# A change to a kernel

A Trainium2 kernel in Tile. Each change is traced through the code before it is run; then its result is given, and at the end why.

## The inputs

From the reference program:

~~~python
kernel_name = 'mk_conv_preact_d4_conv_nchw192_2e6538'
~~~

The reference program's inputs, by name, type and shape:

~~~text
x: float32 [32, 192, 56, 56]
L0_conv_Wqkv: float32 [192, 576]
L0_conv_bqkv: float32 [576]
L0_conv_proj_w: float32 [192, 192]
L0_conv_proj_b: float32 [192]
L0_conv_dwc_w: float32 [192, 1, 3, 3]
L0_conv_dwc_b: float32 [192]
L0_conv_an_bias: float32 [6, 49, 7, 7]
L0_conv_na_bias: float32 [6, 49, 7, 7]
L0_conv_ah_bias: float32 [1, 6, 49, 56, 1]
L0_conv_aw_bias: float32 [1, 6, 49, 1, 56]
L0_conv_ha_bias: float32 [1, 6, 56, 1, 49]
L0_conv_wa_bias: float32 [1, 6, 1, 56, 49]
L1_conv_Wk: float32 [192, 192]
L1_conv_Wv: float32 [192, 192]
L1_conv_Wr: float32 [192, 192]
L1_conv_Wo: float32 [192, 192]
L1_conv_ln_g: float32 [192]
L1_conv_ln_b: float32 [192]
L1_conv_w_decay: float32 [192]
L1_conv_u: float32 [192]
L2_conv_offset: float32 [48, 2]
L3_conv_z: float32 [1, 32, 55, 55]
L3_conv_W1: float32 [64, 32]
L3_conv_b1: float32 [64]
L3_conv_f1: float32 [1, 64, 1, 1]
L3_conv_W2: float32 [64, 64]
L3_conv_b2: float32 [64]
L3_conv_f2: float32 [1, 64, 1, 1]
L3_conv_W3: float32 [192, 64]
L3_conv_deltas: float32 [1, 192, 1, 1]
L3_conv_shift: float32 [1, 192, 1, 1]
L3_conv_bias: float32 [1, 192, 1, 1]
L3_conv_distance_map: float32 [1, 1, 55, 55]
~~~

## The kernel

This version passes the check below. Parts that the changes do not touch are left out, as marked.

~~~python
import math
from contextlib import ExitStack
import numpy as np
import concourse.bass as bass
import concourse.tile as tile
from concourse import mybir
from concourse._compat import with_exitstack
F32 = mybir.dt.float32
I32 = mybir.dt.int32
AF = mybir.ActivationFunctionType
ALU = mybir.AluOpType
AX = mybir.AxisListType
# ... lines 13 to 16 left out
S = 56
# ... lines 18 to 28 left out
POOL = 7
PAIR = 2 * AG
HA = HEADS * AG
GROUP = C // 32
GN_EPS = 1e-5
LN_EPS = 1e-5
KRON = POOL * POOL
WIDTHS = (16, 16, 16, 8)
# ... lines 37 to 41 left out
KH = KS // 2
PERIOD = 83
NF = PERIOD // 2 + 1
BANK = 512
def _resize_matrix():
    at = (np.arange(S) + 0.5) * POOL / S - 0.5
    w = np.maximum(0.0, 1.0 - np.abs(at[:, None] - np.arange(POOL)[None, :]))
    return w / w.sum(1, keepdims=True)
def _constants():
# ... lines 51 to 62 left out
    same = np.kron(np.eye(C // GROUP), np.ones((GROUP, GROUP))) / GROUP
    two = [same[:, 0:128], np.concatenate([same[:, 128:C], same[:, 128:C]], 1)]
    norm4 = np.zeros((128, 2, 2, 128))
    for t in range(2):
        norm4[:, 0, t] = two[t][0:128]
        norm4[0:64, 1, t] = norm4[64:128, 1, t] = 0.5 * two[t][128:C]
# ... lines 69 to 71 left out
    return {
        "spread": spread,
        "norm4": norm4.reshape(128, 4, 128),
# ... lines 75 to 80 left out
        "mean": np.full((T, T), 1.0 / C),
# ... lines 82 to 84 left out
def _spectral_constants():
# ... lines 86 to 97 left out
    back = 2 * np.pi / PERIOD * np.outer(u, p + KH)
    cos, sin = np.cos(back), np.sin(back)
# ... lines 100 to 107 left out
    same = np.arange(2 * R)[:, None] // R == np.arange(2 * R)[None, :] // R
# ... lines 109 to 129 left out
class _Norm:
    def __init__(self, nc, pool, psum, group, tag):
        self.nc, self.pool, self.psum, self.group, self.tag = nc, pool, psum, group, tag
    def tile(self, name, shape):
        return self.pool.tile(shape, F32, name=name, tag=f"gn_{name}", bufs=2)
    def __call__(self, st):
        nc = self.nc
        mv = self.tile("mv", [T, 2, 2])
        for t in range(2):
            nc.vector.bn_aggr(mv[:, t, :], st[:, t].rearrange("p a b -> p (a b)"))
        ps = self.psum.tile([T, BANK], F32, name="gn_ps", tag=self.tag)
        nc.tensor.matmul(ps[:, 0:2], self.group, mv[:, :, 0], start=True, stop=True)
        mean = self.tile("mean", [T, 2])
        nc.vector.tensor_copy(mean, ps[:, 0:2])
        d = self.tile("d", [T, 2])
        nc.vector.tensor_tensor(d, mv[:, :, 0], mean, ALU.subtract)
        nc.vector.tensor_tensor(d, d, d, ALU.mult)
        nc.vector.tensor_tensor(d, d, mv[:, :, 1], ALU.add)
        ps2 = self.psum.tile([T, BANK], F32, name="gn_ps2", tag=self.tag)
        nc.tensor.matmul(ps2[:, 0:2], self.group, d, start=True, stop=True)
        rs = self.tile("rs", [T, 2])
        nc.vector.tensor_scalar(rs, ps2[:, 0:2], GN_EPS, None, ALU.add)
        nc.scalar.activation(rs, rs, AF.Ln)
        nc.scalar.activation(rs, rs, AF.Exp, scale=-0.5)
        nb = self.tile("nb", [T, 2])
        nc.vector.scalar_tensor_tensor(nb, mean, -1.0, rs, ALU.mult, ALU.mult)
        return mean, rs, nb
@with_exitstack
def make_filter(ctx: ExitStack, tc: tile.TileContext, a, consts, filt, spectra):
    nc = tc.nc
    cp = ctx.enter_context(tc.tile_pool(name="f_c", bufs=1))
    wp = ctx.enter_context(tc.tile_pool(name="f_w", bufs=2))
# ... lines 162 to 194 left out
    def sine(ps, b, f):
# ... lines 196 to 200 left out
        nc.vector.tensor_scalar(m, m, BIG, None, ALU.subtract)
# ... lines 202 to 221 left out
    for t in range(2):
        decay = wp.tile([T, P2], F32, name="decay", tag="decay")
        nc.scalar.activation(decay, dist, AF.Exp, scale=nd[:, t : t + 1])
# ... lines 225 to 234 left out
    NI, PR = 16, 2 * (S + 1)
# ... lines 236 to 240 left out
    def psum():
        return pp.tile([128, BANK], F32, name="ps", tag="ps")
    for c0 in range(0, C, 2 * NI):
# ... lines 244 to 250 left out
        _rows_to_spectra(nc, psum, t, f1, y, NI // 2)
        g = wp.tile([84, 2 * NI, 2, 42], F32, name="g", tag="g")
        for i0, m in _batches(NI):
            for i in range(2):
                ps = psum()
# ... lines 256 to 263 left out
def attention(ctx: ExitStack, tc: tile.TileContext, a, k, x1):
# ... lines 265 to 267 left out
    xp = ctx.enter_context(tc.tile_pool(name="a_x", bufs=2))
    wp = ctx.enter_context(tc.tile_pool(name="a_w", bufs=2))
    sp = ctx.enter_context(tc.tile_pool(name="a_s", bufs=2))
    pp = ctx.enter_context(tc.tile_pool(name="a_p", bufs=4, space=PSUM))
    mm = nc.tensor.matmul
# ... lines 273 to 275 left out
    def psum():
        return pp.tile([128, 2, BANK], F32, name="ps", tag="ps")
# ... lines 278 to 280 left out
            nc.sync.dma_start(out=to(t), in_=ap)
        return t
    def all_of(t):
        return t
    pairs = _Pairs(nc, cp)
    qkv, qkvb = a["L0_conv_Wqkv"], a["L0_conv_bqkv"]
    def taking(name, col):
        return (
            const(f"{name}_a", [128, C], (all_of, qkv[0:128, col : col + C])),
            const(
                f"{name}_c",
                [65, C],
                (lambda t: t[0:64], qkv[128:C, col : col + C]),
                (lambda t: t[64:65], qkvb[col : col + C].unsqueeze(0)),
            ),
        )
    def giving(name, row):
        w = a["L0_conv_WqkvT"]
        return (
            const(f"{name}_a", [128, C + 1], (all_of, w[row : row + 128])),
            const(f"{name}_c", [64, C + 1], (all_of, w[row + 128 : row + C])),
        )
    wq, wv = taking("wq", 0), taking("wv", 2 * C)
    wqT, wkT = giving("wqT", 0), giving("wkT", C)
    proj = pairs.blocks("proj", a["L0_conv_proj_w"])
    pb, dwb = pairs.vector("pb", a["L0_conv_proj_b"]), pairs.vector("dwb", a["L0_conv_dwc_b"])
    dw = a["L0_conv_dwc_w"].rearrange("p o h w -> p (o h w)")
    dww = const(
        "dww",
        [128, 2, 9],
        (lambda t: t[:, 0, :], dw[0:128]),
        (lambda t: t[UP, 1, :], dw[128:C]),
        (lambda t: t[LOW, 1, :], dw[128:C]),
    )
    ident = const("ident", [128, 128], (all_of, k["ident"]))
    norm4 = const("norm4", [128, 4, 128], (all_of, k["norm4"]))
    heads = const("heads", [PAIR, 2 * HD], (all_of, k["heads"]))
    NK = len(WIDTHS)
    xs_a = [cp.tile([128, S * w], F32, name=f"xs_a{j}", tag=f"xs_a{j}") for j, w in enumerate(WIDTHS)]
    xs_c = [cp.tile([128, S * w], F32, name=f"xs_c{j}", tag=f"xs_c{j}") for j, w in enumerate(WIDTHS)]
    for j, w in enumerate(WIDTHS):
        nc.sync.dma_start(out=xs_c[j][64:KC], in_=k["spread"][:, S * STARTS[j] : S * (STARTS[j] + w)])
    def coefficients(name, grid, cols, rows):
        t = cp.tile([128, 2 * NK, HA], F32, name=name, tag=name)
        nc.gpsimd.memset(t, 0.0)
        g = grid.rearrange("(y x) c -> y x c", x=POOL)
        for j, w in enumerate(WIDTHS):
            for h in range(2):
                y0, x0 = 3 * h, GRID[j]
                nc.sync.dma_start(out=t[65:93, 2 * j + h], in_=rows[28 * h : 28 * h + 28])
                nc.sync.dma_start(out=t[93 : 93 + w, 2 * j + h], in_=cols[STARTS[j] : STARTS[j] + w])
                for y in range(4):
                    nc.sync.dma_start(out=t[109 + 4 * y : 113 + 4 * y, 2 * j + h], in_=g[y0 + y, x0 : x0 + 4])
        return t
    gk_c = coefficients("gk_c", a["anT"], a["awT"], a["ahT"])
    gq_c = coefficients("gq_c", a["naT"], a["waT"], a["haT"])
    agents_b = [
        (
            cp.tile([128, 4 * AG], F32, name=f"ag_a{i}", tag=f"ag_a{i}"),
            cp.tile([64, 2 * AG], F32, name=f"ag_c{i}", tag=f"ag_c{i}"),
        )
        for i in range(2)
    ]
    v_a = cp.tile([128, S + 2, S + 2], F32, name="v_a", tag="v_a")
    v_c = cp.tile([128, S // 2 + 2, S + 2], F32, name="v_c", tag="v_c")
    for t in (*agents_b[0], *agents_b[1], v_a, v_c):
        nc.gpsimd.memset(t, 0.0)
    def small(name, shape):
        return sp.tile(shape, F32, name=name, tag=name)
    def by_half(t):
        return t.rearrange("p (h y) x -> p h y x", h=2)
    def sizes(j):
        w = WIDTHS[j]
        return w, 28 * w, 28 * w // SUB
    def block(ps, j):
        w, n, _ = sizes(j)
        return ps[:, :, :n].rearrange("p h (y x) -> p h y x", x=w)
    def load(b):
        x = xp.tile([128, S, S], F32, name="x_a", tag="x_a"), xp.tile([128, S // 2, S], F32, name="x_c", tag="x_c")
        nc.sync.dma_start(out=x[0], in_=a["x"][b, 0:128])
# ... lines 361 to 367 stand in the diff
            nc.vector.bn_stats(st_a[:, i], flat[0][:, i * 448 : (i + 1) * 448])
        for i in range(4):
            nc.vector.bn_stats(st_c[:, i], flat[1][:, i * 392 : (i + 1) * 392])
# ... lines 371 to 399 stand in the diff
        fours = small("fours", [64, 2 * POOL, POOL])
        for h, r in HALVES:
            nc.vector.tensor_reduce(
                fours[:, h * POOL : (h + 1) * POOL], by_x[1][r].rearrange("p (w y) q -> p w q y", y=4), AX.X, ALU.add
            )
        nc.vector.tensor_tensor(
# ... lines 406 to 414 stand in the diff
        for i, cols in enumerate((slice(0, 128), slice(128, C))):
            n = (128, 64)[i]
            for s in range(2):
                mm(ps[:n, i, :AG], wq[s][:, cols], pools[s], start=(s == 0), stop=(s == 1))
        for h in range(HEADS):
            t, i = divmod(h, 4)
            r = slice(i * HD, (i + 1) * HD)
            nc.scalar.mul(ag[t][r, i * AG : (i + 1) * AG], ps[r, t, :AG], HD**-0.5)
        return ag
    def seen(ag, w, to_c, name):
        ps = psum()
        for i, cols in enumerate((slice(0, 128), slice(128, C + 1))):
            n = (128, 65)[i]
            mm(ps[:n, i, : 4 * AG], w[0][:, cols], ag[0], start=True, stop=True)
            mm(ps[:n, i, 4 * AG : HA], w[1][:, cols], ag[1], start=True, stop=True)
        g = small(name, [128, HA])
        nc.scalar.copy(g, ps[:, 0, :HA])
        nc.scalar.copy(to_c[0:65], ps[0:65, 1, :HA].unsqueeze(1).to_broadcast([65, 2 * NK, HA]))
        return g
    def normed(x, rs, nb, j):
        w, n, _ = sizes(j)
        cols = slice(STARTS[j], STARTS[j] + w)
        nc.scalar.activation(
            xs_a[j].rearrange("p (y x) -> p y x", x=w), x[0][:, :, cols], AF.Identity, bias=nb[:, 0:1], scale=rs[:, 0:1]
        )
        for h, r in HALVES:
            nc.scalar.activation(
                xs_c[j][0:64, h * n : (h + 1) * n].rearrange("p (y x) -> p y x", x=w),
                x[1][r, :, cols],
                AF.Identity,
                bias=nb[r, 1:2],
                scale=rs[r, 1:2],
            )
    def find_v(j):
        w, n, _ = sizes(j)
        cols = slice(1 + STARTS[j], 1 + STARTS[j] + w)
        half = [slice(h * n, (h + 1) * n) for h in range(2)]
        ps = psum()
        for h in range(2):
            mm(ps[:, h, :n], wv[0][:, 0:128], xs_a[j][:, half[h]], start=True, stop=False)
            mm(ps[:, h, :n], wv[1][:, 0:128], xs_c[j][0:65, half[h]], start=False, stop=True)
        nc.scalar.copy(by_half(v_a[:, 1 : S + 1, cols]), block(ps, j))
        flat = wp.tile([128, 3, CH], F32, name="v", tag="v", bufs=2)
        nc.scalar.copy(flat[:, 0:2, :n], ps[:, :, :n])
        ps = psum()
        for h, r in HALVES:
            mm(ps[r, 0, :n], wv[0][:, 128:C], xs_a[j][:, half[h]], start=True, stop=False)
        for h, r in HALVES:
            mm(ps[r, 0, :n], wv[1][:, 128:C], xs_c[j][0:65, half[h]], start=False, stop=True)
        nc.scalar.copy(v_c[:, 1:29, cols], ps[:, 0, :n].rearrange("p (y x) -> p y x", x=w))
        nc.scalar.copy(flat[:, 2, :n], ps[:, 0, :n])
        nc.scalar.copy(v_c[UP, 29, cols], ps[LOW, 0, 0:w])
        nc.scalar.copy(v_c[LOW, 0, cols], ps[UP, 0, n - w : n])
        return flat
    def convolve(j):
        w, n, _ = sizes(j)
        o = []
        for t, (v, rows) in enumerate(((v_a, S), (v_c, S // 2))):
            dst = wp.tile([128, rows, w], F32, name="o", tag=f"o{t}{j}", bufs=1)
            def tap(i):
                y, x = i // 3, STARTS[j] + i % 3
                return v[:, y : y + rows, x : x + w]
            nc.scalar.activation(dst, tap(4), AF.Identity, bias=dwb[:, t : t + 1], scale=dww[:, t, 4:5])
            for i in (0, 1, 2, 3, 5, 6, 7, 8):
                nc.vector.scalar_tensor_tensor(dst, tap(i), dww[:, t, i : i + 1], dst, ALU.mult, ALU.add)
            o.append(dst.rearrange("p y x -> p (y x)"))
        return o
    def weigh(j, g, low, sums):
        _, n, _ = sizes(j)
        prs = []
        for p in range(3):
            cols = slice(p * PAIR, (p + 1) * PAIR)
            ps = psum()
            for h in range(2):
                px = slice(h * n, (h + 1) * n)
                mm(ps[P2, h, :n], g[:, cols], xs_a[j][:, px], start=True, stop=False)
                mm(ps[P2, h, :n], gk_c[0:KC, 2 * j + h, cols], xs_c[j][0:KC, px], start=False, stop=True)
            nc.vector.tensor_reduce(low[:, j, p : p + 1], ps[P2, :, :n], AX.XY, ALU.max, negate=True)
            pr = wp.tile([PAIR, 2, CH], F32, name="pr", tag="weights", bufs=5)
            nc.scalar.activation(
                pr[:, :, :n], ps[P2, :, :n], AF.Exp, bias=low[:, j, p : p + 1], accum_out=sums[:, j, p : p + 1]
# ... lines 496 to 498 left out
    def turn(j, prs, v):
        _, _, ns = sizes(j)
        vT = wp.tile([SUB, 4, 3 * 128], F32, name="vT", tag="vT")
        for s0 in range(0, ns, 2):
            ps = psum()
# ... lines 504 to 508 left out
        prT = wp.tile([SUB, 8, HA], F32, name="prT", tag="turned", bufs=2)
        for q in range(0, 2 * ns, 2):
            ps = psum()
# ... lines 512 to 519 left out
    def gather(j, prT, vT, got):
        _, _, ns = sizes(j)
        ps = psum()
        for p in range(3):
            out = ps[P2, 0, p * 64 : (p + 1) * 64]
            for q in range(2 * ns):
                h, s = divmod(q, ns)
                c = h * 128 + p * 64 if p < 2 else 256 + h * 64
                mm(out, prT[:, q, p * PAIR : (p + 1) * PAIR], vT[:, s, c : c + 64], start=(q == 0), stop=(q == 2 * ns - 1))
        nc.vector.tensor_copy(got[:, j], ps[P2, 0, :C])
    def join(low, sums, got):
        m = small("m", [PAIR, 3])
        nc.vector.tensor_reduce(m, low.rearrange("p j a -> p a j"), AX.X, ALU.min)
        f = small("f", [PAIR, NK, 3])
        nc.vector.tensor_tensor(f, m.unsqueeze(1).to_broadcast([PAIR, NK, 3]), low, ALU.subtract)
        nc.scalar.activation(f, f, AF.Exp)
        nc.vector.tensor_tensor(sums, sums, f, ALU.mult)
        den = small("den", [PAIR, 3])
        nc.vector.tensor_reduce(den, sums.rearrange("p j a -> p a j"), AX.X, ALU.add)
        nc.vector.reciprocal(den, den)
        nc.vector.tensor_tensor(f, f, den.unsqueeze(1).to_broadcast([PAIR, NK, 3]), ALU.mult)
        by_pair = got.rearrange("p j (a d) -> p (j a) d", a=3)
        nc.vector.tensor_tensor(
            by_pair, by_pair, _bc(f.rearrange("p j a -> p (j a)"), [PAIR, NK * 3, 2 * HD]), ALU.mult
        )
        values = small("values", [PAIR, 3, 2 * HD])
        nc.vector.tensor_reduce(values.rearrange("p a d -> p (a d)"), got.rearrange("p j c -> p c j"), AX.X, ALU.add)
        nc.vector.tensor_tensor(values, values, heads.unsqueeze(1).to_broadcast([PAIR, 3, 2 * HD]), ALU.mult)
        return values
    def ask(j, g):
        _, _, ns = sizes(j)
        pq = wp.tile([SUB, 8, HA], F32, name="pq", tag="turned", bufs=2)
        for q0 in range(0, 2 * ns, 4):
            for q in range(q0, q0 + 4, 2):
                ps = psum()
                for i in range(2):
                    px = slice((q + i) * SUB, (q + i + 1) * SUB)
                    mm(ps[:SUB, i, :HA], xs_a[j][:, px], g, start=True, stop=False)
                    mm(ps[:SUB, i, :HA], xs_c[j][0:KC, px], gq_c[0:KC, 2 * j + (q + i) // ns], start=False, stop=True)
                by_head = ps[:SUB, :, :HA].rearrange("p i (h g) -> p i h g", g=AG)
                mx = sp.tile([SUB, 2, HEADS], F32, name="mx", tag="mx", bufs=4)
                nc.vector.tensor_reduce(mx, by_head, AX.X, ALU.max)
                nc.vector.tensor_tensor(
                    pq[:, q : q + 2].rearrange("p i (h g) -> p i h g", g=AG),
                    by_head,
                    _bc(mx, [SUB, 2, HEADS, AG]),
                    ALU.subtract,
                )
            flat = pq[:, q0 : q0 + 4].rearrange("p i c -> p (i c)")
            rows = flat.rearrange("p (r g) -> p r g", g=AG)
            nc.scalar.activation(flat, flat, AF.Exp)
            sm = sp.tile([SUB, 4 * HEADS], F32, name="sm", tag="sm", bufs=4)
            nc.vector.tensor_reduce(sm, rows, AX.X, ALU.add)
            nc.vector.reciprocal(sm, sm)
            nc.vector.tensor_tensor(rows, rows, _bc(sm, [SUB, 4 * HEADS, AG]), ALU.mult)
        return pq
    def turn_back(j, pq):
        _, n, ns = sizes(j)
        out = []
        for p in range(3):
            ps = psum()
            for q in range(2 * ns):
                h, s = divmod(q, ns)
                nc.tensor.transpose(
                    ps[P2, h, s * SUB : (s + 1) * SUB], pq[:, q, p * PAIR : (p + 1) * PAIR], ident[:SUB, :SUB]
                )
            t = wp.tile([PAIR, 2, CH], F32, name="pqT", tag="weights", bufs=5)
            nc.scalar.copy(t[:, :, :n], ps[P2, :, :n])
            out.append(t)
        return out
    def answer(j, pqT, values, o):
        _, n, _ = sizes(j)
        ps = psum()
        for h in range(2):
            for p, r in HALVES:
                mm(ps[r, h, :n], values[:, p], pqT[p][:, h, :n], start=True, stop=True)
        got = o[0].rearrange("p (h n) -> p h n", h=2)
        nc.vector.tensor_tensor(got, got, ps[:, :, :n], ALU.add)
        ps = psum()
        for h, r in HALVES:
            mm(ps[r, 0, :n], values[:, 2], pqT[2][:, h, :n], start=True, stop=True)
        nc.vector.tensor_tensor(o[1], o[1], ps[:, 0, :n], ALU.add)
    def project(j, o, x):
        w, n, _ = sizes(j)
        cols = slice(STARTS[j], STARTS[j] + w)
        srcs = [[o[0][:, :n]], [o[0][:, n:]], [o[1]]]
        ps = psum()
        pairs.outer(proj, [[ps[:, h, :n]] for h in range(2)], srcs)
        xv = by_half(x[0][:, :, cols])
        nc.vector.scalar_tensor_tensor(xv, block(ps, j), pb[:, 0:1], xv, ALU.add, ALU.add)
        ps = psum()
        pairs.inner(proj, [ps[:, 0, :n]], srcs)
        xv = x[1][:, :, cols]
        nc.vector.scalar_tensor_tensor(
# ... lines 614 to 662 stand in the diff
class _Pairs:
    def __init__(self, nc, pool):
        self.nc, self.pool = nc, pool
    def blocks(self, name, ap):
        nc = self.nc
        aa = self.pool.tile([128, 128], F32, name=f"{name}_aa", tag=f"{name}_aa")
        ca = self.pool.tile([128, 128], F32, name=f"{name}_ca", tag=f"{name}_ca")
        ac = self.pool.tile([128, 64], F32, name=f"{name}_ac", tag=f"{name}_ac")
        cc = self.pool.tile([128, 128], F32, name=f"{name}_cc", tag=f"{name}_cc")
        nc.gpsimd.memset(cc, 0.0)
        nc.sync.dma_start(out=aa, in_=ap[0:128, 0:128])
        nc.sync.dma_start(out=ac, in_=ap[0:128, 128:C])
        for r in (slice(0, 64), slice(64, 128)):
            nc.sync.dma_start(out=ca[r], in_=ap[128:C, 0:128])
            nc.sync.dma_start(out=cc[r, r], in_=ap[128:C, 128:C])
        return aa, ca, ac, cc
    def vector(self, name, ap):
        t = self.pool.tile([128, 2], F32, name=name, tag=name)
        self.nc.sync.dma_start(out=t[:, 0:1], in_=ap[0:128].unsqueeze(1))
        for r in (slice(0, 64), slice(64, 128)):
            self.nc.sync.dma_start(out=t[r, 1:2], in_=ap[128:C].unsqueeze(1))
        return t
    def outer(self, w, outs, srcs):
        aa, ca, _, _ = w
        mm = self.nc.tensor.matmul
        for t in range(2):
            for h, out in enumerate(outs[t]):
                mm(out, aa, srcs[t][h], start=True, stop=False)
        for h in range(len(outs[0])):
            for t, r in enumerate((slice(0, 64), slice(64, 128))):
                mm(outs[t][h], ca[r], srcs[2][h][r], start=False, stop=True)
    def inner(self, w, outs, srcs):
        _, _, ac, cc = w
        mm = self.nc.tensor.matmul
        for h, out in enumerate(outs):
            mm(out, cc, srcs[2][h], start=True, stop=False)
        for h, out in enumerate(outs):
            for t, r in enumerate((slice(0, 64), slice(64, 128))):
                mm(out[r], ac, srcs[t][h], start=False, stop=True)
@with_exitstack
def scan_pairs(ctx: ExitStack, tc: tile.TileContext, a, k, x1, x2, rs2, wogT, count):
    nc = tc.nc
    NB = x1.shape[0]
    cp = ctx.enter_context(tc.tile_pool(name="s_c", bufs=1))
    kp = ctx.enter_context(tc.tile_pool(name="s_k", bufs=3 * NM))
    wp = ctx.enter_context(tc.tile_pool(name="s_w", bufs=12))
    sp = ctx.enter_context(tc.tile_pool(name="s_s", bufs=2))
    pp = ctx.enter_context(tc.tile_pool(name="s_p", bufs=4, space=PSUM))
    pairs = _Pairs(nc, cp)
    blocks = pairs.blocks
    def small(name, shape):
        return cp.tile(shape, F32, name=name, tag=name)
    def turned():
        ps = pp.tile([128, 2, BANK], F32, name="ps", tag="ps")
        return ps, ps[:, :, :HM], [ps[:, h, :HM] for h in range(2)]
    def parts(t):
        return [t[:, h * HM : (h + 1) * HM] for h in range(2)]
    wo = [small("wo_a", [128, C]), small("wo_c", [64, C])]
    lg = [small("lg_a", [128, 1]), small("lg_c", [64, 1])]
    lb = [small("lb_a", [128, 1]), small("lb_c", [64, 1])]
    cen = [small("cen_a", [128, C]), small("cen_c", [64, C])]
    for i, r in enumerate((slice(0, 128), slice(128, C))):
        nc.sync.dma_start(out=wo[i], in_=a["L1_conv_WoT"][r])
        nc.sync.dma_start(out=lg[i], in_=a["L1_conv_ln_g"][r].unsqueeze(1))
        nc.sync.dma_start(out=lb[i], in_=a["L1_conv_ln_b"][r].unsqueeze(1))
        nc.sync.dma_start(out=cen[i], in_=k["centre"][r])
    cb = small("cb", [128, 2])
    ps, _, _ = turned()
    for out, cols in ((ps[:, 0, 0:1], slice(0, 128)), (ps[0:64, 0, 1:2], slice(128, C)), (ps[64:128, 0, 1:2], slice(128, C))):
        for i in range(2):
            nc.tensor.matmul(out, wo[i][:, cols], lb[i], start=(i == 0), stop=(i == 1))
    nc.vector.tensor_copy(cb, ps[:, 0, 0:2])
    for i in range(2):
        nc.vector.tensor_scalar(wo[i], wo[i], lg[i], None, ALU.mult)
    for i, r in enumerate((slice(0, 128), slice(128, C))):
        n = (128, 64)[i]
        ps, _, _ = turned()
        for s in range(2):
            nc.tensor.matmul(ps[:n, 0, :C], cen[s][:, r], wo[s], start=(s == 0), stop=(s == 1))
        turn = wp.tile([128, C], F32, name="turn", tag="turn", bufs=1)
# ... lines 743 to 745 left out
    wog, centre, mean_w, group = (
        blocks("wog", wogT), blocks("cen", k["centre"]), blocks("mean", k["mean192"]), blocks("grp", k["group192"])
# ... lines 748 to 750 left out
    nc.scalar.activation(eu, eu, AF.Exp)
    w = small("w", [128, 2])
    nc.scalar.activation(w, wd, AF.Exp)
    nc.vector.tensor_scalar(w, w, -1.0, None, ALU.mult)
    decay, near, far = small("decay", [128, 2]), small("near", [128, 2]), small("far", [128, 2])
    nc.scalar.activation(far, w, AF.Exp)
    z = small("z", [128, 2])
# ... lines 758 to 767 left out
    nc.vector.tensor_tensor(near, near, far, ALU.subtract)
    nc.vector.tensor_tensor(near, near, z, ALU.mult)
    nc.vector.tensor_tensor(decay, near, far, ALU.add)
    eps = small("eps", [128, 1])
    nc.vector.memset(eps, 4.0 * LN_EPS)
    kept_a, kept_c = small("kept_a", [128, 2, NB // 4, 2]), small("kept_c", [128, 2, NB // 4])
    fine = small("fine", [128, NB // 2])
# ... lines 775 to 795 left out
    def norm(st):
        mv = sp.tile([128, 3, 2], F32, name="mv", tag="mv")
        for t in range(3):
            nc.vector.bn_aggr(mv[:, t, :], st[:, t].rearrange("p a b -> p (a b)"))
        src = [mv[:, t, 0:1] for t in range(3)]
        mean = sp.tile([128, 3], F32, name="mean", tag="mean")
        d = sp.tile([128, 3], F32, name="d", tag="d")
        for step in range(2):
            ps, _, _ = turned()
            for t, r in enumerate((slice(0, 64), slice(64, 128))):
                nc.tensor.matmul(ps[:, t, 1:2], group[0], src[t], start=True, stop=False)
                nc.tensor.matmul(ps[:, t, 1:2], group[1][r], src[2][r], start=False, stop=True)
            pairs.inner(group, [ps[:, 1, 2:3]], [[s] for s in src])
            if step == 0:
                nc.vector.tensor_copy(mean[:, 0:2], ps[:, :, 1])
                nc.vector.tensor_copy(mean[:, 2:3], ps[:, 1, 2:3])
                nc.vector.tensor_tensor(d, mv[:, :, 0], mean, ALU.subtract)
                nc.vector.tensor_tensor(d, d, d, ALU.mult)
                nc.vector.tensor_tensor(d, d, mv[:, :, 1], ALU.add)
                src = [d[:, t : t + 1] for t in range(3)]
            else:
                rs = sp.tile([128, 3], F32, name="rs", tag="rs")
                nc.vector.tensor_scalar(rs[:, 0:2], ps[:, :, 1], GN_EPS, None, ALU.add)
                nc.vector.tensor_scalar(rs[:, 2:3], ps[:, 1, 2:3], GN_EPS, None, ALU.add)
        nc.scalar.activation(rs, rs, AF.Ln)
        nc.scalar.activation(rs, rs, AF.Exp, scale=-0.5)
        nb = sp.tile([128, 3], F32, name="nb", tag="nb")
        nc.vector.scalar_tensor_tensor(nb, mean, -1.0, rs, ALU.mult, ALU.mult)
        return mean, rs, nb
# ... lines 825 to 830 left out
    nxt = stats_for(0)
    for p in range(NB // 2):
        _, rs, nb = nxt
# ... lines 834 to 837 left out
        def normed(m, rs=rs, nb=nb, p=p):
            xs = load(p, m)
            xn = [wp.tile([128, MC], F32, name="xn", tag="t") for _ in range(3)]
            for t in range(3):
                nc.scalar.activation(xn[t], xs[t], AF.Identity, bias=nb[:, t : t + 1], scale=rs[:, t : t + 1])
            return xs, [parts(t) for t in xn]
        def scan(m, t, carry, rev):
            b, e = bv[m][t], ek[m][t]
            c = eu[:, of(t)]
            got = []
            for i, src in enumerate((b, e)):
# ... lines 849 to 853 left out
                if rev:
                    out, data = out[:, ::-1], src[:, ::-1]
                else:
                    data = src[:, :]
                nc.vector.tensor_tensor_scan(out, decay[:, of(t)].to_broadcast([128, MC]), data, at, ALU.mult, ALU.add)
                nc.gpsimd.tensor_copy(at, s[:, last : last + 1])
                nc.vector.scalar_tensor_tensor(before, src, c, before, ALU.mult, ALU.add)
                got.append(before)
            return got
        def inverse(den, m, t, which, seen=seen):
            nc.scalar.activation(den, den, AF.Ln)
            nc.scalar.activation(den, den, AF.Exp, scale=-1.0, accum_out=seen[:, which, 3 * m + t : 3 * m + t + 1])
# ... lines 866 to 872 left out
        for m in range(NM):
            _, xn = normed(m)
            for tiles in ((0, 1), (2,)):
                for wt in (wk, wv):
                    ps = [turned() for _ in tiles]
# ... lines 878 to 881 left out
                    for t, (_, both, _) in zip(tiles, ps):
                        if wt is wk:
                            nc.scalar.activation(
                                ek[m][t].rearrange("p (h n) -> p h n", h=2), both, AF.Exp,
# ... lines 886 to 896 left out
        if p + 1 < NB // 2:
            nxt = stats_for(p + 1)
        carry = start()
        st2 = new_stats("st2")
        for m in reversed(range(NM)):
            xs, xn = normed(m)
            h = y[m]
            for tiles in ((0, 1), (2,)):
                ps = [turned() for _ in tiles]
# ... lines 906 to 909 left out
                for t, (_, both, _) in zip(tiles, ps):
                    g = wp.tile([128, MC], F32, name="g", tag="t")
                    nc.scalar.activation(
                        g.rearrange("p (h n) -> p h n", h=2), both, AF.Exp, scale=-1.0,
                        accum_out=seen[:, 3, 3 * m + t : 3 * m + t + 1],
                    )
                    nc.scalar.activation(g, g, AF.Ln, bias=1.0)
                    nc.scalar.activation(g, g, AF.Exp, scale=-1.0)
# ... lines 918 to 924 left out
            for tiles in ((0, 1), (2,)):
                ps = [turned() for _ in tiles]
# ... lines 927 to 936 left out
            for tiles in ((0, 1), (2,)):
                pv, po = [turned() for _ in tiles], [turned() for _ in tiles]
# ... lines 939 to 944 left out
                for t, (_, var, _), (_, out, _) in zip(tiles, pv, po):
                    rd = wp.tile([128, MC], F32, name="rd", tag="t")
                    rdh = rd.rearrange("p (h n) -> p h n", h=2)
                    nc.scalar.activation(rdh, var, AF.Ln, bias=eps)
                    nc.scalar.activation(rd, rd, AF.Exp, scale=-0.5)
# ... lines 950 to 955 left out
        mean, rs, _ = norm(st2)
# ... lines 957 to 959 left out
        nc.vector.tensor_copy(row, _bc(mean, [128, 3, S]))
# ... lines 961 to 964 left out
        nc.vector.tensor_reduce(fine[:, p : p + 1], seen.rearrange("p a b -> p (a b)"), AX.X, ALU.min)
# ... lines 966 to 969 left out
    bad = small("bad", [128, 1])
    nc.vector.tensor_reduce(bad, fine, AX.X, ALU.min)
# ... lines 972 to 974 left out
    ones = small("ones", [128, 1])
    nc.vector.memset(ones, 1.0)
    ps, _, _ = turned()
# ... lines 978 to 980 left out
def scan_guarded(ctx: ExitStack, tc: tile.TileContext, a, k, x1, x2, rs2):
# ... lines 982 to 986 left out
    wp = ctx.enter_context(tc.tile_pool(name="g_w", bufs=2))
    sp = ctx.enter_context(tc.tile_pool(name="g_s", bufs=2))
# ... lines 989 to 1001 left out
    mean_w = const("mean_w", [T, T], k["mean"])
    norm = _Norm(nc, sp, pp, group, "mm")
    cb = cp.tile([T, 2], F32, name="cb", tag="cb")
    for t in range(2):
        pc = pp.tile([T, BANK], F32, name="pc", tag="mm")
# ... lines 1007 to 1013 left out
    nc.scalar.activation(w, wd, AF.Exp)
# ... lines 1015 to 1025 left out
    def wkv(kc, vc, t, carry, num, den, rev):
# ... lines 1027 to 1044 left out
        nc.gpsimd.tensor_tensor(b2, kc, o[:, 1:], ALU.subtract)
        nc.vector.tensor_tensor(a3, o[:, 0:L], o[:, 1:], ALU.subtract)
        nc.scalar.activation(b2, b2, AF.Exp)
        nc.scalar.activation(a2, a3, AF.Exp, bias=w[:, t : t + 1])
        nc.scalar.activation(a3, a3, AF.Exp, bias=nu[:, t : t + 1])
# ... lines 1050 to 1057 left out
    nxt = load(0)
    for b in range(NB):
        x = nxt
        if b + 1 < NB:
            nxt = load(b + 1)
# ... lines 1063 to 1066 left out
        _, rs, nb = norm(st)
        def normed(j, x=x, rs=rs, nb=nb):
            xn = wp.tile([T, 2, CH], F32, name="xn", tag="xn")
            for t in range(2):
                nc.scalar.activation(
                    xn[:, t, :],
                    x[:, t, j * CH : (j + 1) * CH],
                    AF.Identity,
                    bias=nb[:, t : t + 1],
                    scale=rs[:, t : t + 1],
                )
            return xn
        def through(wt, xn, t):
            ps = pp.tile([T, BANK], F32, name="ps", tag="mm")
# ... lines 1081 to 1085 left out
        for t in range(2):
            kt, vt, nf, df = (hp.tile([T, N], F32, name=n, tag="half") for n in ("kt", "vt", "nf", "df"))
            carry = None
            for j in range(NJ):
                cs = slice(j * CH, (j + 1) * CH)
                xn = normed(j)
# ... lines 1092 to 1095 left out
            for j in reversed(range(NJ)):
# ... lines 1097 to 1100 left out
                xn = normed(j)
                er = wp.tile([T, CH], F32, name="er", tag="gate")
                nc.scalar.activation(er, through(wr, xn, t), AF.Exp, scale=-1.0)
# ... lines 1104 to 1126 left out
                nc.scalar.activation(rd, pv[:, :CH], AF.Ln, bias=eps)
                nc.scalar.activation(rd, rd, AF.Exp, scale=-0.5)
# ... lines 1129 to 1135 left out
        mean, rs, _ = norm(st2)
# ... lines 1137 to 1139 left out
        nc.vector.tensor_copy(row, _bc(mean, [T, 2, S]))
# ... lines 1141 to 1147 left out
def channel_blocks(ctx: ExitStack, tc: tile.TileContext, a, k, x2, rs2, spectra, out):
    nc = tc.nc
    NB = out.shape[0]
    NI, NG = NB // 2, NB // 4
    PR = 2 * (S + 1)
    cp = ctx.enter_context(tc.tile_pool(name="d_c", bufs=1))
    xp = ctx.enter_context(tc.tile_pool(name="d_x", bufs=15))
    wp = ctx.enter_context(tc.tile_pool(name="d_w", bufs=2))
    sp = ctx.enter_context(tc.tile_pool(name="d_s", bufs=2))
# ... lines 1157 to 1162 left out
    ones, lags, diff_y, diff_x, at = (const(n, k[n]) for n in ("ones_rows", "lags", "diff_y", "diff_x", "at_rows"))
    eps = cp.tile([PR, 1], F32, name="eps", tag="eps")
    nc.vector.memset(eps, GN_EPS)
# ... lines 1166 to 1174 left out
    nc.vector.tensor_scalar(rnd, rnd, BIG, None, ALU.subtract)
    gs = cp.tile([PR, NP * 2, 3], F32, name="gs", tag="gs")
    nc.vector.tensor_tensor(off, off, rnd, ALU.subtract)
# ... lines 1178 to 1181 left out
    nc.scalar.activation(gs, gs, AF.Exp, scale=-2.0)
    gsum = cp.tile([PR, NP * 2], F32, name="gsum", tag="gsum")
    nc.vector.tensor_reduce(gsum, gs, AX.X, ALU.add)
# ... lines 1185 to 1199 left out
    def matrices(n):
        if n in made:
            return made[n]
        got = []
        for d, diff in ((1, diff_y), (0, diff_x)):
# ... lines 1205 to 1215 left out
                ps = pp.tile([128, BANK], F32, name="ps", tag="ps", bufs=4)
# ... lines 1217 to 1219 left out
            got.append(mat)
        made.clear()
        made[n] = got
        return got
    def psum():
        return pp.tile([128, BANK], F32, name="ps", tag="ps", bufs=4)
    class Group:
        pass
    def begin(n):
        q = Group()
        q.n, q.x, q.padded = n, [], []
        q.scale = sp.tile([2 * S, GROUP, NG, 2], F32, name="scale", tag="scale")
        for i in range(2):
            nc.sync.dma_start(
                out=q.scale[S * i : S * (i + 1)], in_=rs2[n * GROUP : (n + 1) * GROUP, i].partition_broadcast(S)
# ... lines 1235 to 1239 left out
    def shift(q, j):
# ... lines 1241 to 1245 left out
        turned = wp.tile([2 * S, NG, 2, S + 1], F32, name="turned", tag="turned")
        for g0 in range(0, NG, 4):
            n = min(4, NG - g0)
            ps = psum()
# ... lines 1250 to 1257 left out
            nc.vector.tensor_tensor(
                turned[:, g0 : g0 + n].rearrange("p g s h -> p (g s) h"),
                ps[: 2 * S, : n * PR].rearrange("p (g h) -> p g h", h=S + 1),
                _bc(q.scale[:, j, g0 : g0 + n].rearrange("p g s -> p (g s)"), [2 * S, 2 * n, S + 1]),
                ALU.mult,
            )
        for g0 in range(0, NG, 4):
            n = min(4, NG - g0)
            ps = psum()
            for g in range(n):
                nc.tensor.matmul(
                    ps[:PR, g * 2 * S : (g + 1) * 2 * S],
                    turned[:, g0 + g].rearrange("p s h -> p (s h)"),
# ... lines 1271 to 1276 left out
        nc.vector.tensor_reduce(q.sums[:, 0, j, :], x, AX.X, ALU.add)
        q.x.append(x)
    def means(q, i):
        ps = psum()
# ... lines 1281 to 1283 left out
    def middle(q):
        q.mean = sp.tile([PR, NI], F32, name="mean", tag="mean")
        nc.vector.tensor_copy(q.mean, means(q, 0))
    def centre(q, j):
        t = padded[(q.n * GROUP + j) % len(padded)]
        nc.vector.tensor_tensor(t[:, :, 0:S], q.x[j], _bc(q.mean, [PR, NI, S]), ALU.subtract)
        sq = wp.tile([PR, NI, S], F32, name="sq", tag="sq")
        nc.scalar.activation(sq, t[:, :, 0:S], AF.Square)
        nc.vector.tensor_reduce(q.sums[:, 1, j, :], sq, AX.X, ALU.add)
        q.padded.append(t)
    def spread(q):
        q.rs = sp.tile([PR, NI], F32, name="rs", tag="rs")
        nc.scalar.activation(q.rs, means(q, 1), AF.Ln, bias=eps)
        nc.scalar.activation(q.rs, q.rs, AF.Exp, scale=-0.5)
    def convolve(q, j):
        c = q.n * GROUP + j
        y = wp.tile([128, NI, 2, 42], F32, name="y", tag="y")
        _rows_to_spectra(nc, psum, q.padded[j], f1, y, NG)
        real, imag = (wp.tile([84, NI, 2, 42], F32, name=n, tag=n) for n in ("real", "imag"))
        gr, gi = (q.g[:, j, i, :].unsqueeze(1) for i in range(2))
        for i0, n in _batches(NI):
# ... lines 1305 to 1316 left out
            nc.vector.tensor_tensor(to[0], a0, a1, ALU.subtract)
# ... lines 1318 to 1322 left out
        for i0 in range(0, NI, 4):
            n = min(4, NI - i0)
            ps = psum()
# ... lines 1326 to 1338 left out
        for i0 in range(0, NI, 8):
            n = min(8, NI - i0)
            ps = psum()
            got = ps[:PR, : n * S].rearrange("p (g w) -> p g w", w=S)
            for m in range(2):
                nc.tensor.matmul(got, f4[:, m, :], z[:, i0 : i0 + n, m, :], start=(m == 0), stop=(m == 1))
            o = wp.tile([PR, 8, S], F32, name="o", tag="o")[:, :n]
            nc.vector.tensor_tensor(o, got, _bc(q.rs[:, i0 : i0 + n], [PR, n, S]), ALU.mult)
# ... lines 1347 to 1351 left out
    before = None
    for n in range(C // GROUP + 1):
        q = begin(n) if n < C // GROUP else None
        for j in range(GROUP):
# ... lines 1356 to 1364 left out
            if before is not None:
                convolve(before, j)
        if q is not None:
            spread(q)
        before = q
def _batches(n):
    parts = -(-n // 6)
    at = [i * n // parts for i in range(parts + 1)]
    return [(i, j - i) for i, j in zip(at, at[1:])]
def _rows_to_spectra(nc, psum, padded, f1, y, ng):
    flat = padded.rearrange("p g w -> p (g w)")
    for g0 in range(0, ng, 3):
        n = min(3, ng - g0)
        ps = psum()
# ... lines 1379 to 1382 left out
        got = ps[:, : n * 168].rearrange("p (g s m u) -> p g s m u", s=2, m=2, u=42)
        for i in range(2):
            for m in range(2):
                nc.scalar.copy(
                    y[64 * m : 64 * m + 64, 2 * g0 + i : 2 * (g0 + n) : 2], got[64 * i : 64 * i + 64, :, :, m, :]
# ... lines 1388 to 1445 left out
~~~

## The check

Each version is built for the chip and then run in the instruction-level simulator with its race detector on. The run must end, and the outputs must be finite and agree with the reference within bounds. A version can fail by a data race, a semaphore race, a deadlock, NaN or inf, wrong values, a read of memory that it has not written, or a refusal by the build. The simulator fills memory that was never written with NaN and refuses most reads of bytes that still belong to an earlier tile. Tile gives a tile its slot at its first write; tiles of one tag take their slots in the order in which the code first writes them, while other ready work may be reordered; a deadlock over slots is found when the kernel is built. The race detector takes semaphore waits and drains, with what follows from them, as order. Queue order serves between TensorE's matmuls and transposes, except in the row-tile case below; on another engine it does not order a compute instruction's write after an earlier compute instruction's read, whatever the distance. It also counts as data races, when nothing orders them, two engines on one PSUM bank and 32-partition quadrant, reads included; two matmuls from different row tiles of one tiling mode into one bank and quadrant; and two Pool instructions in which different Q7 cores both read or both write the same 16 partitions, the cores being counted from each operand's start partition. A wait on an engine's compute instruction covers its earlier compute instructions. Most reads of SBUF or PSUM bytes last written under another tensor's name are refused, padding included.

## Change 1, to the kernel above

~~~diff
--- before.py
+++ after.py
@@ -361,7 +361,7 @@
         for h, r in HALVES:
             nc.sync.dma_start(out=x[1][r], in_=a["x"][b, 128:C, 28 * h : 28 * h + 28])
         return x
-    def statistics(x):
+    def moments(x):
         st_a, st_c = small("st_a", [128, 7, 6]), small("st_c", [128, 4, 6])
         flat = [t.rearrange("p y x -> p (y x)") for t in x]
         for i in range(7):
@@ -371,29 +371,12 @@
         mv = small("mv", [128, 2, 2])
         nc.vector.bn_aggr(mv[:, 0], st_a.rearrange("p a b -> p (a b)"))
         nc.vector.bn_aggr(mv[:, 1], st_c.rearrange("p a b -> p (a b)"))
-        def grouped(src):
-            ps = psum()
-            for t in range(2):
-                for s in range(2):
-                    mm(ps[:, 0, t : t + 1], norm4[:, 2 * s + t], src[s], start=(s == 0), stop=(s == 1))
-            return ps[:, 0, 0:2]
-        mean = small("mean", [128, 2])
-        nc.vector.tensor_copy(mean, grouped([mv[:, t, 0:1] for t in range(2)]))
-        d = small("d", [128, 2])
-        nc.vector.tensor_tensor(d, mv[:, :, 0], mean, ALU.subtract)
-        nc.vector.tensor_tensor(d, d, d, ALU.mult)
-        nc.vector.tensor_tensor(d, d, mv[:, :, 1], ALU.add)
-        rs, nb = small("rs", [128, 2]), small("nb", [128, 2])
-        nc.vector.tensor_scalar(rs, grouped([d[:, t : t + 1] for t in range(2)]), GN_EPS, None, ALU.add)
-        nc.scalar.activation(rs, rs, AF.Ln)
-        nc.scalar.activation(rs, rs, AF.Exp, scale=-0.5)
-        nc.vector.scalar_tensor_tensor(nb, mean, -1.0, rs, ALU.mult, ALU.mult)
-        rs64 = small("rs64", [128, 2])
-        nc.vector.tensor_scalar(rs64, rs, 1.0 / (S // POOL) ** 2, None, ALU.mult)
         pool_a, pool_c = small("pool_a", [128, AG]), small("pool_c", [65, AG])
         by_x = [wp.tile([128, n, POOL], F32, name="by_x", tag=f"by_x{n}", bufs=1) for n in (S, S // 2)]
         for t in range(2):
-            nc.vector.tensor_reduce(by_x[t].rearrange("p y q -> p (y q)"), x[t].rearrange("p y (q x) -> p (y q) x", x=8), AX.X, ALU.add)
+            nc.vector.tensor_reduce(
+                by_x[t].rearrange("p y q -> p (y q)"), x[t].rearrange("p y (q x) -> p (y q) x", x=8), AX.X, ALU.add
+            )
         nc.vector.tensor_reduce(
             pool_a.rearrange("p (w q) -> p w q", w=POOL), by_x[0].rearrange("p (w y) q -> p w q y", y=8), AX.X, ALU.add
         )
@@ -406,9 +389,33 @@
             pool_c[0:64].rearrange("p (w q) -> p w q", w=POOL), fours[:, 0::2], fours[:, 1::2], ALU.add
         )
         nc.vector.memset(pool_c[64:65], 1.0)
+        return mv, (pool_a, pool_c)
+    def grouped(src):
+        ps = psum()
+        for t in range(2):
+            for s in range(2):
+                mm(ps[:, 0, t : t + 1], norm4[:, 2 * s + t], src[s], start=(s == 0), stop=(s == 1))
+        return ps[:, 0, 0:2]
+    def spread_of(mv):
+        mean = small("mean", [128, 2])
+        nc.vector.tensor_copy(mean, grouped([mv[:, t, 0:1] for t in range(2)]))
+        d = small("d", [128, 2])
+        nc.vector.tensor_tensor(d, mv[:, :, 0], mean, ALU.subtract)
+        nc.vector.tensor_tensor(d, d, d, ALU.mult)
+        nc.vector.tensor_tensor(d, d, mv[:, :, 1], ALU.add)
+        return mean, d
+    def scaling(mean, d, pools):
+        pool_a, pool_c = pools
+        rs, nb = small("rs", [128, 2]), small("nb", [128, 2])
+        nc.vector.tensor_scalar(rs, grouped([d[:, t : t + 1] for t in range(2)]), GN_EPS, None, ALU.add)
+        nc.scalar.activation(rs, rs, AF.Ln)
+        nc.scalar.activation(rs, rs, AF.Exp, scale=-0.5)
+        nc.vector.scalar_tensor_tensor(nb, mean, -1.0, rs, ALU.mult, ALU.mult)
+        rs64 = small("rs64", [128, 2])
+        nc.vector.tensor_scalar(rs64, rs, 1.0 / (S // POOL) ** 2, None, ALU.mult)
         nc.vector.tensor_scalar(pool_a, pool_a, rs64[:, 0:1], nb[:, 0:1], ALU.mult, ALU.add)
         nc.vector.tensor_scalar(pool_c[0:64], pool_c[0:64], rs64[0:64, 1:2], nb[0:64, 1:2], ALU.mult, ALU.add)
-        return rs, nb, (pool_a, pool_c)
+        return rs, nb
     def find_agents(b, pools):
         ag = agents_b[b % 2]
         ps = psum()
@@ -614,49 +621,60 @@
             xv, ps[:, 0, :n].rearrange("p (y x) -> p y x", x=w), pb[:, 1:2], xv, ALU.add, ALU.add
         )
     nxt = load(0)
-    rs, nb, pools = statistics(nxt)
+    mv, pools = moments(nxt)
+    rs, nb = scaling(*spread_of(mv), pools)
     ag = find_agents(0, pools)
     gk = seen(ag, wkT, gk_c, "gk_a")
     for j in range(NK):
         normed(nxt, rs, nb, j)
+    v = {0: find_v(0), 1: find_v(1)}
     for b in range(NB):
         x, more = nxt, b + 1 < NB
         if more:
             nxt = load(b + 1)
         low, sums, got = small("low", [PAIR, NK, 3]), small("sums", [PAIR, NK, 3]), small("got", [PAIR, NK, C])
-        o, turned, v = {}, {}, {0: find_v(0)}
+        o, turned, asked, back = {}, {}, {}, {}
         for j in range(NK):
             prs = weigh(j, gk, low, sums)
             if j == 0:
                 gq = seen(ag, wqT, gq_c, "gq_a")
-            if j > 0:
+            else:
                 gather(j - 1, *turned[j - 1], got)
-            if j + 1 < NK:
-                v[j + 1] = find_v(j + 1)
-            if j > 0:
-                o[j - 1] = convolve(j - 1)
             turned[j] = turn(j, prs, v[j])
-        asked, back = {}, {}
-        for t in range(NK + 2):
+            if j + 2 < NK:
+                v[j + 2] = find_v(j + 2)
+            if j == NK - 1:
+                asked[0] = ask(0, gq)
+                gather(j, *turned[j], got)
+                if more:
+                    mv, pools = moments(nxt)
+            o[j] = convolve(j)
+        for t in range(1, NK + 2):
             if t < NK:
                 asked[t] = ask(t, gq)
-            if t == 0:
-                gather(NK - 1, *turned[NK - 1], got)
-                o[NK - 1] = convolve(NK - 1)
+            if t == 1:
                 values = join(low, sums, got)
-            if 1 <= t <= NK:
+                if more:
+                    mean, d = spread_of(mv)
+            if t <= NK:
                 back[t - 1] = turn_back(t - 1, asked[t - 1])
+            if more and t >= NK:
+                v[t - NK] = find_v(t - NK)
             if t >= 2:
                 project(t - 2, o[t - 2], x)
-            if 1 <= t <= NK:
+            if t <= NK:
                 answer(t - 1, back[t - 1], values, o[t - 1])
             if more and t == 1:
-                rs, nb, pools = statistics(nxt)
+                rs, nb = scaling(mean, d, pools)
             if more and t == 2:
                 ag = find_agents(b + 1, pools)
+                normed(nxt, rs, nb, 0)
+            if more and t == 3:
                 gk = seen(ag, wkT, gk_c, "gk_a")
-            if more and t >= 2:
-                normed(nxt, rs, nb, t - 2)
+                normed(nxt, rs, nb, 1)
+                normed(nxt, rs, nb, 2)
+            if more and t == 4:
+                normed(nxt, rs, nb, 3)
         nc.sync.dma_start(out=x1[b, 0:128], in_=x[0].rearrange("p y x -> p (y x)"))
         for h, r in HALVES:
             nc.sync.dma_start(out=x1[b, 128:C, 1568 * h : 1568 * h + 1568], in_=x[1][r].rearrange("p y x -> p (y x)"))
~~~

### Trace

1. The diff, hunk by hunk.
   - `statistics` becomes `moments`. It keeps `st_a`, `st_c`, `mv`, the pool reductions, `fours`, `by_x` and the memset of `pool_c[64:65]`, and returns `mv, (pool_a, pool_c)`.
   - `grouped` moves out. `spread_of` holds `mean` and `d`. `scaling` holds `rs`, `nb`, `rs64` and the in-place scaling of the pools.
   - The prologue adds `v = {0: find_v(0), 1: find_v(1)}`, tag "v" with 2 bufs.
   - The j loop gives `turn(j)`, then `find_v(j + 2)`; at j=3 `ask(0)`, `gather(3)` and `moments(nxt)`; then `convolve(j)`.
   - The t loop runs 1..5. `join` is at t=1, `find_v` of the next image at t=4 and 5, and the `normed` calls at t=2, 3, 3 and 4.

2. Names and arguments. `scaling(*spread_of(mv), pools)` passes mean, d, pools to `scaling(mean, d, pools)`. `grouped` uses `norm4`, `mm` and `psum`, all in the outer function. The main body now binds `mean`, `d`, `v` and `mv`. The printed inner functions that use such names bind their own, as in `for t, (v, rows) in enumerate(...)` and the parameter v of `turn`. No capture goes wrong.

3. Arithmetic of the split. `pool_c[0:64]` is reduced and row 64 set to 1 in `moments`; `scaling` multiplies rows 0 to 63 only; `find_agents` reads all 65. `scaling` at t=1 precedes `find_agents` at t=2. The values are the same as before, and the `grouped` group for column t=0 closes before the start flag of t=1 clears bits in that bank. The Trainium skill's PSUM page says that such a clear drops bits and not data, so column 0 keeps its finished sum.

4. Tag "v", 2 slots. Prologue: v0 in slot A, v1 in slot B. At j=0, `turn(0)` reads v0, then `find_v(2)` takes A. At j=1, `turn(1)` reads v1, then `find_v(3)` takes B. j=2 and j=3 read v2 and v3 and allocate nothing. At t=4 the next v0 takes A, whose reader `turn(2)` is earlier; at t=5 v1 takes B after `turn(3)`. On the next image v[0] and v[1] are the fresh tiles, while v[2] and v[3] are replaced before their turn. No three are live at once.

5. Does `find_v` overwrite `v_a` or `v_c` before a convolution reads them? `convolve(j)` reads columns STARTS[j] to STARTS[j]+w+1, which needs blocks j-1, j and j+1. j=0 needs block 1, filled in the prologue. j=1 needs block 2, filled at j=0. j=2 needs block 3, filled at j=1. j=3 needs the zero border, memset once. The next image's write to block 0 comes at t=4, after `convolve(3)` at the end of the j loop. The edge rows `v_c[UP, 29, cols]` and `v_c[LOW, 0, cols]` keep to the same columns. Tile orders the cross-engine reads and writes on these named tiles.

6. Is `xs_a[j]` or `xs_c[j]` replaced while the current image needs it? Readers are `find_v(j)`, `weigh(j)` and `ask(j)`. `ask(0)` is at j=3 and `normed(0)` at t=2. `ask(1)` is at t=1 and `ask(2)` at t=2, with `normed(1)` and `normed(2)` at t=3. `ask(3)` is at t=3 and `normed(3)` at t=4. Each overwrite follows its last reader. The other way: `find_v(0)` at t=4 follows `normed(0)`, `find_v(1)` at t=5 follows `normed(1)`, and `find_v(2)` and `find_v(3)` run in the next image. All four blocks are normalised by t=4. Rows 64 and up of `xs_c` are never rewritten.

7. Tag "turned", 2 bufs, shared by `prT` and `pq`. The sequence is prT0, prT1, prT2, prT3, pq0, pq1, pq2, pq3. pq0 takes prT2's slot; `gather(2)` ran at j=3 ahead of `turn(3)`. prT3 is still held while `ask(0)` runs, in the other slot, and `gather(3)` follows. pq1 at t=1 takes prT3's slot. pq2 at t=2 takes pq0's slot, after `turn_back(0)` at t=1. pq3 at t=3 follows `turn_back(1)` at t=2. The next prT0 needs pq2's slot, read by `turn_back(2)` at t=3. No wait points forward, so no slot cycle arises.

8. Tag "weights", 5 bufs. Three `pr` tiles per `weigh(j)` are all read in `turn(j)` before `weigh(j+1)`. Three `pqT` tiles come from `turn_back(t-1)`, and `answer(t-1)` reads them in the same t. `project` and `find_v` between them take none. Three live tiles out of five fit. Tag "vT" has 2 bufs by its pool; vT3 lives to `gather(3)` with no later "vT" ahead of it.

9. Output tiles `o{t}{j}` with bufs=1. `convolve(0)` of the next image follows `project(0)` at t=2, and `convolve(3)` follows `project(3)` at t=5. Within an image, `answer(j)` at t=j+1 precedes `project(j)` at t=j+2.

10. Join and gather. `gather(0..2)` run at j=1..3, and `gather(3)` runs in the j=3 trip, after `ask(0)`. All four blocks of `got`, `low` and `sums` exist before `join` at t=1. `values` exists before `answer(0)` in the same trip.

11. Coefficients. `seen(ag, wkT, gk_c, ...)` at t=3 rewrites `gk_c`, whose last reader is `weigh(3)`. `gq_c` is rewritten at j=0 of the next image, after `ask(3)` at t=3, and its `ag` is still that image's own, since `find_agents(b + 1)` only runs at t=2. `agents_b` alternates by image.

12. The small tags have 2 bufs. `mv`, `pool_a`, `pool_c`, `mean`, `d`, `rs` and `nb` each gain one tile per image; the older set's last readers, `normed` and `find_agents`, lie an image back. `by_x` with bufs=1 is consumed inside `moments`. The x tiles: `load(b+1)` needs the slot of image b-1, whose stores were issued at the end of its iteration. `moments(nxt)` reads tiles fully loaded by DMA.

13. PSUM. Every `psum()` tile is 2 banks and 4 bufs fill 8 banks. The longest hold remains one tile per helper, with its evacuations following directly; `find_v` finishes with its first before the second. Moving whole helpers creates no new sharing of a bank. SBUF gains no tag or larger shape.

14. Edge trips. For the last image `more` is false, so `moments`, `spread_of`, `scaling`, the `find_v` calls at t=4 and 5, and `normed` are all skipped, and `mean` and `d` are not used. `asked[0]` is set in the j loop and read at t=1.

15. Weighing. The change reorders whole helpers under Tile's own dependencies, and each moved read finds its writer earlier in the code. The riskiest new access is the next image's `find_v(0)` at t=4, which writes `v_a` and reads `xs_a[0]`. It is closed by `o[j] = convolve(j)` standing inside the finished j loop and by `normed(nxt, rs, nb, 0)` at t=2. A pass is expected; what remains is in unprinted parts such as `turn`.

Verdict before the run: it passes the check (chance of passing: 93 in 100).

### Result

The version passed the check. It also gave the right result on a Trainium2 chip.

## Why change 1 passed

A near version deadlocked:

~~~text
DeadlockException: Deadlock detected!
Tile x_a_2065 (needed by I-2067, InstDMACopy from kernel.py::360) is waiting for a slot of tag 'x_a' (without tag= or offset=, a tile's tag is its name) of pool 'a_x' (bufs=2); all of that tag's slots are held by x_a_1080, x_a_956.
Tile x_c_2066 (needed by I-2068, InstDMACopy from kernel.py::362) is waiting for a slot of tag 'x_c' (without tag= or offset=, a tile's tag is its name) of pool 'a_x' (bufs=2); all of that tag's slots are held by x_c_1081, x_c_957.
Tile pq_1631 (needed by I-1639, InstTensorTensor from kernel.py::569) is waiting for a slot of tag 'turned' of pool 'a_w' (bufs=2); all of that tag's slots are held by pq_1540, prT_1523.
[cut]
~~~

From that version to this one:

~~~diff
--- before.py
+++ after.py
@@ -646,4 +646,5 @@
             if j == NK - 1:
                 asked[0] = ask(0, gq)
+                gather(j, *turned[j], got)
                 if more:
                     mv, pools = moments(nxt)
@@ -653,5 +654,4 @@
                 asked[t] = ask(t, gq)
             if t == 1:
-                gather(NK - 1, *turned[NK - 1], got)
                 values = join(low, sums, got)
                 if more:
~~~

The place most easily broken is tag "turned", `bufs=2`, shared by `prT` and `pq`. Its first writes run prT0, prT1, prT2, prT3, pq0, pq1. With `asked[0] = ask(0, gq)` moved into the j=3 trip, both slots are then held, by prT3 and pq0. pq1 is first written by `ask(1)` at t=1 and needs prT3's slot, which is freed only after `gather(3)`. The line `gather(j, *turned[j], got)` under `if j == NK - 1:` places that reader before `ask(1)`.

In the near version `gather(NK - 1, *turned[NK - 1], got)` stood under `if t == 1:`, behind `asked[t] = ask(t, gq)`. The message shows the outcome: `pq_1631` waits while `pq_1540` and `prT_1523` hold all slots of 'turned'. Likely these are pq1, pq0 and prT3. prT3's release waits for a gather placed after the write that needs the slot. Tile may reorder ready work, but by the code this gather cannot go ahead: its own `ps` tile is first written after those of `ask(1)`, which take four `psum()` tiles, all that `bufs=4` gives, and each is read by a subtract that writes pq1. The cut message does not show that part. pq0's reader, `turn_back(0)`, also comes later in that trip. The waits on `x_a_2065` and `x_c_2066` are likely a consequence, since the x slots stay held while the images cannot finish; the message is cut. The deciding rule, that first writes of one tag follow code order and a slot needs its old readers done, comes from the check's text and the message.

The trace in hindsight. The forecast was right. Step 7 decided it: it lists the "turned" sequence and notes that prT3 is held during `ask(0)`, that `gather(3)` follows, and that pq1 takes that slot at t=1. Step 10 used the same gather only for the data of `join`. Recounted, the two "v" slots, five "weights" slots and the `xs_a` reader order hold. Steps 8 and 12 lean on left-out parts: the end of `weigh`, the body of `turn`, and who else uses the small tags. The result settles these doubts for the build, the simulator and the chip run.

To carry over. When a helper that allocates from a two-slot tag is moved earlier, list the first writes of that tag in code order and check that, before each one, the last reader of all but one of the earlier tiles has already been written. Here the reader `gather` of the last block had to come before the second `ask`.
